# Graph message passing with layernorm, edge matmul and scatter-add by source

A Trainium2 kernel in raw Bass, and a series of changes to it. Each change is traced through the code, then its result is given.

The sync queue copies `x` into `out` in 125 chunks over five semaphores and loads the weights, while the pool queue gathers source and destination rows of each 128-edge tile into `xg` and later adds result rows from `ring` into `out`. The vector and scalar engines normalise each tile in place in `xg`, with its statistics in two-bank buffers and a Newton step on the reciprocal deviation, and the tensor engine transposes it and multiplies it by weights split into high and low float32r parts. Messages of two or three neighbouring tiles are summed per source by matmuls with the equality matrix `same`, and duplicate sources inside a group are sent to spare rows past `N`. The vector, scalar and tensor engines each run their own software-pipelined loop over `step`, partly unrolled and partly in `Fori`, and semaphore counts such as `agg_done` and `scattered` order the engines.

## The reference

~~~python
import numpy as np
import jax
import jax.numpy as jnp
def _softmax(x, axis=-1):
    return jax.nn.softmax(x, axis=axis)
def _gelu(x):
    return jax.nn.gelu(x, approximate=True)
def _silu(x):
    return jax.nn.silu(x)
def _sigmoid(x):
    return jax.nn.sigmoid(x)
def _layernorm(x, axis=-1, eps=1e-05):
    m = jnp.mean(x, axis=axis, keepdims=True)
    v = jnp.var(x, axis=axis, keepdims=True)
    return (x - m) / jnp.sqrt(v + eps)
def _scatter_add(tgt, idx, src, axis=0):
    return tgt.at[idx].add(src)
def _segment_sum(src, seg, n):
    return jax.ops.segment_sum(src, seg, n)
kernel_name = 'mk_gnn_preln_d1_gnn_r64_dbebd1'
def setup_inputs(seed: int=0):
    np.random.seed(seed)
    _w = jnp.asarray
    def _rec_inputs():
        import jax
        import jax.numpy as jnp
        _gk = jax.random.key(seed)
        x = -8.776e-05 + 1 * jax.random.normal(jax.random.fold_in(_gk, 1), (50000, 512), jnp.float32)
        src = jax.random.randint(jax.random.fold_in(_gk, 2), (12500,), 0, 50000, jnp.int32)
        dst = jnp.minimum((50000 * jax.random.uniform(jax.random.fold_in(_gk, 3), (12500,)) ** 2.0).astype(jnp.int32), 49999)
        _o = jnp.argsort(dst, stable=True)
        src = src[_o]
        dst = dst[_o]
        return (x, src, dst)
    x, src, dst = _rec_inputs()
    def _L0_gnn_setup():
        import jax, jax.numpy as jnp
        import numpy as np
        N_NODES = 10000
        N_EDGES = 2500
        D_FEAT = 512
        OUT_CH = 512
        key = jax.random.key(seed)
        k1, k2, k3, k4 = jax.random.split(key, 4)
        x = jax.random.normal(k1, (N_NODES, D_FEAT), dtype=jnp.float32)
        edge_index = jax.random.randint(k2, (N_EDGES, 2), 0, N_NODES, dtype=jnp.int64)
        W = jax.random.normal(k3, (OUT_CH, 2 * D_FEAT), dtype=jnp.float32) / np.sqrt(2 * D_FEAT)
        b = jax.random.normal(k4, (OUT_CH,), dtype=jnp.float32) * 0.01
        return {'x': x, 'edge_index': edge_index, 'num_local_nodes': N_NODES, 'W': W, 'b': b}
    _L0_gnn_all = _L0_gnn_setup()
    _L0_gnn_in = {k: v for k, v in _L0_gnn_all.items() if k in ('W', 'b')}
    del _L0_gnn_all
    return {'x': x, 'src': src, 'dst': dst, 'L0_gnn_W': _L0_gnn_in['W'], 'L0_gnn_b': _L0_gnn_in['b']}
def reference(x, src, dst, L0_gnn_W, L0_gnn_b):
    import jax
    import jax.numpy as jnp
    def _L0_gnn_ref(x, edge_index, num_local_nodes, W, b):
        import jax, jax.numpy as jnp
        import numpy as np
        N_NODES = 10000
        N_EDGES = 2500
        D_FEAT = 512
        OUT_CH = 512
        src = edge_index[:, 0]
        tgt = edge_index[:, 1]
        x_i = x[src]
        x_j = x[tgt]
        x_ij = jnp.concatenate([x_i, x_j], axis=1)
        m_ij = jax.nn.relu(x_ij @ W.T + b)
        out = jax.ops.segment_sum(m_ij, src, num_segments=num_local_nodes)
        return out
    edge_index_t = jnp.stack([src, dst], axis=1)
    h = jnp.maximum(_layernorm(x, axis=-1), 0.0)
    x = x + _L0_gnn_ref(h, edge_index_t, 50000, L0_gnn_W, L0_gnn_b)
    return x
_drawn_inputs = setup_inputs
def setup_inputs(seed=0):
    import zlib
    import numpy as np
    out = dict(_drawn_inputs(seed))
    spreads = {}
    factors = {'L0_gnn_b': 8.0}
    for name, (base, spread) in spreads.items():
        noise = np.random.default_rng([zlib.crc32(name.encode()), seed]).standard_normal(out[name].shape)
        drawn = base * np.exp(spread * noise) if base else spread * noise
        out[name] = jnp.asarray(drawn.astype(out[name].dtype))
    for name, factor in factors.items():
        out[name] = (out[name] * factor).astype(out[name].dtype)
    return out
~~~

## The kernel

This version passes the check below.

~~~python
import concourse.bass as bass
from concourse import mybir
from contextlib import ExitStack
def gnn_message_passing_kernel(
    nc: bass.Bass,
    x: bass.AP,
    node_cols: bass.AP,
    src_rows: bass.AP,
    w_chunks: bass.AP,
    bias: bass.AP,
    out: bass.AP,
):
    F32 = mybir.dt.float32
    F32R = mybir.dt.float32r
    I32 = mybir.dt.int32
    ALU = mybir.AluOpType
    ACT = mybir.ActivationFunctionType
    P = 128
    N, D = x.shape
    TILES = node_cols.shape[1] // 2
    OUT = bias.shape[1]
    SIDES = 2
    KD = D // P
    K = SIDES * KD
    EPS = 1e-5
    TRIPLES = 12
    FIRST3 = TILES - 2 - 3 * TRIPLES
    GROUPS = ([(f, 2) for f in range(0, FIRST3, 2)] + [(f, 3) for f in range(FIRST3, TILES - 2, 3)]
              + [(TILES - 2, 2)])
    W_LOADS = 4
    W_FIRST = 2
    XS = 8
    RAMP = 4
    RING = 52
    FIRST_ADD = 56
    ROWS = 4
    LANES = 32
    COPY_RUNS = 16
    COPY_ROWS = COPY_RUNS * 25
    COPIES = N // COPY_ROWS
    COPY_SLOTS = 5
    COPY_AHEAD = 3
    SMALL_ROUNDS = 2
    SMALL_PIECE = 5 * D * 4
    assert N % COPY_ROWS == 0 and COPIES % COPY_SLOTS == 0 and TILES % 8 == 2 and RING % 8 == 4 and OUT == D and D == 512
    assert FIRST_ADD <= RING + 4 <= TILES - 12 and FIRST3 >= RING + 4 and FIRST3 % 2 == 0 and TRIPLES % 2 == 0
    ctx = ExitStack()
    with ctx:
        def sb(name, shape, dt):
            return ctx.enter_context(nc.sbuf_tensor(name, shape, dt))
        def ps(name, shape):
            return ctx.enter_context(nc.psum_tensor(name, shape, F32))
        def sem(name):
            return ctx.enter_context(nc.semaphore(name))
        w_hi = sb("w_hi", [P, K, OUT], F32R)
        w_lo = sb("w_lo", [P, K, OUT], F32R)
        bias_bc = sb("bias_bc", [P, OUT], F32)
        node_i = sb("node_i", [P, 2 * TILES], I32)
        src_f = sb("src_f", [P, TILES], F32)
        spare_i = sb("spare_i", [P, 3], I32)
        spare_f = sb("spare_f", [P, 3], F32)
        to_spare = sb("to_spare", [P, TILES], F32)
        identity = sb("identity", [P, P], F32)
        earlier = sb("earlier", [P, 3 * P], F32)
        eps = sb("eps", [P, 1], F32)
        warm = sb("warm", [P, 1], F32)
        add_i = sb("add_i", [P, TILES], I32)
        xg = sb("xg", [P, XS, SIDES, D], F32)
        stats = sb("stats", [P, 2, SIDES, 6], F32)
        mean_var = sb("mean_var", [P, 2, SIDES, 2], F32)
        std = sb("std", [P, 2, SIDES], F32)
        rough = sb("rough", [P, 2, SIDES], F32)
        newton = sb("newton", [P, 2, 3, SIDES], F32)
        rstd = sb("rstd", [P, 2, SIDES], F32)
        neg_mean = sb("neg_mean", [P, 2, SIDES], F32)
        ht_hi = sb("ht_hi", [P, 2, SIDES, KD * P], F32R)
        ht_lo = sb("ht_lo", [P, 2, SIDES, KD * P], F32R)
        row_lanes = sb("row_lanes", [P, ROWS, 2 * P], I32)
        src_row = sb("src_row", [P, 3 * P], I32)
        same = sb("same", [P, 6, P], F32R)
        found = sb("found", [P, 3 * P], F32)
        count = sb("count", [P, 2], F32)
        move = sb("move", [P, 2], F32)
        zb = sb("zb", [P, OUT], F32)
        m_hi = sb("m_hi", [P, 3, OUT], F32R)
        m_lo = sb("m_lo", [P, 3, OUT], F32R)
        ring = sb("ring", [P, RING, OUT], F32)
        ht_ps = [[ps(f"ht_ps{b}{s}", [P, KD * P]) for s in range(SIDES)] for b in range(2)]
        z_ps = [ps(f"z_ps{b}", [P, OUT]) for b in range(2)]
        agg_ps = [ps(f"agg_ps{b}", [P, OUT]) for b in range(2)]
        nodes_loaded = sem("nodes_loaded")
        w_loaded = [sem(f"w_loaded{n}") for n in range(W_LOADS)]
        bias_loaded = sem("bias_loaded")
        copied = [sem(f"copied{j}") for j in range(COPY_SLOTS)]
        consts = sem("consts")
        eps_made = sem("eps_made")
        spare_made = sem("spare_made")
        x_arrived = [sem(f"x_arrived{b}") for b in range(XS)]
        first_arrived = [sem(f"first_arrived{s}") for s in range(SIDES)]
        first_mean = sem("first_mean")
        first_std = sem("first_std")
        first_rstd = sem("first_rstd")
        lanes_made = sem("lanes_made")
        row_arrived = [sem(f"row_arrived{b}") for b in range(ROWS)]
        row_spread = sem("row_spread")
        scattered = sem("scattered")
        src_cast = sem("src_cast")
        w_hi_ready = sem("w_hi_ready")
        w_lo_ready = sem("w_lo_ready")
        stats_done = sem("stats_done")
        var_ready = sem("var_ready")
        std_ready = sem("std_ready")
        rstd_done = sem("rstd_done")
        mean_ready = sem("mean_ready")
        centred = sem("centred")
        h_ready = sem("h_ready")
        transposed = sem("transposed")
        hi_ready = sem("hi_ready")
        lo_ready = sem("lo_ready")
        mm_done = sem("mm_done")
        biased = sem("biased")
        mhi_ready = sem("mhi_ready")
        mlo_ready = sem("mlo_ready")
        same_ready = sem("same_ready")
        counted = sem("counted")
        moved = sem("moved")
        add_ready = sem("add_ready")
        agg_done = sem("agg_done")
        ring_filled = sem("ring_filled")
        last_filled = sem("last_filled")
        def place(t, b):
            if not isinstance(t, int) or t < FIRST3:
                return b, t - b, 2
            if t >= TILES - 2:
                return 1 - b, t - b, 2
            pos = (t - FIRST3) % 3
            return pos, t - pos, 3
        def sums_before(t, b):
            pos, first, size = place(t, b)
            if isinstance(t, int) and first == 0:
                return 0
            last = place(first - 1, 1)[2] if isinstance(t, int) else 2
            return first - last + min(pos + 1, last)
        block = ctx.enter_context(nc.Block(no_gpsimd_drain=True))
        @block.sync
        def _(sp):
            sp.dma_start(node_i[:, :], node_cols).then_inc(nodes_loaded, 16)
            out_runs = out[0:N, :].rearrange("(c a b) d -> c a (b d)", a=COPY_RUNS, c=COPIES)
            x_runs = x.rearrange("(c a b) d -> c a (b d)", a=COPY_RUNS, c=COPIES)
            sp.dma_start(out_runs[0], x_runs[0], max_dma_last_dim=SMALL_PIECE).then_inc(copied[0], 16)
            w_of = w_chunks.rearrange("p (k o) -> p k o", o=OUT)
            for n in range(W_LOADS):
                if n == 2:
                    for side in range(SIDES):
                        sp.wait_ge(first_arrived[side], 16)
                ks = slice(n * K // W_LOADS, (n + 1) * K // W_LOADS)
                sp.dma_start(ring[:, ks, :], w_of[:, ks, :]).then_inc(w_loaded[n], 16)
            sp.dma_start(bias_bc[:, :], bias.to_broadcast([P, OUT])).then_inc(bias_loaded, 16)
            rounds = COPIES // COPY_SLOTS
            def copy(n, j, piece=None):
                if j >= COPY_AHEAD:
                    sp.wait_ge(copied[j - COPY_AHEAD], 16 * (n + 1))
                elif not (isinstance(n, int) and n == 0):
                    sp.wait_ge(copied[j - COPY_AHEAD + COPY_SLOTS], 16 * n)
                sp.dma_start(out_runs[COPY_SLOTS * n + j], x_runs[COPY_SLOTS * n + j], max_dma_last_dim=piece
                             ).then_inc(copied[j], 16)
            for n in range(SMALL_ROUNDS):
                for j in range(0 if n else 1, COPY_SLOTS):
                    copy(n, j, SMALL_PIECE)
            with sp.Fori(SMALL_ROUNDS, rounds) as n:
                for j in range(COPY_SLOTS):
                    copy(n, j)
            sp.wait_ge(scattered, 16 * TILES)
        @block.gpsimd
        def _(pool):
            def gather_side(t, s):
                b = t % XS
                if s == 0 and t >= RAMP:
                    pool.wait_ge(transposed, SIDES * (max(t - XS, (t - RAMP + 1) // 2) + 1))
                if t == 0 and s == 0:
                    pool.wait_ge(nodes_loaded, 16)
                column = s * TILES + t
                nc.gpsimd.indirect_dma_start(
                    out=xg[:, b, s, :], out_offset=None, in_=x,
                    in_offset=bass.IndirectOffsetOnAxis(ap=node_i[:, column:column + 1], axis=0),
                    bounds_check=last_node, oob_is_err=False
                ).then_inc(first_arrived[s] if t == 0 else x_arrived[b], 16)
            def add(group):
                first, size = GROUPS[group]
                if group == 0:
                    for j in range(COPY_SLOTS):
                        pool.wait_ge(copied[j], 16 * (COPIES // COPY_SLOTS))
                else:
                    pool.wait_ge(scattered, 16 * first)
                if group < len(GROUPS) - 1:
                    pool.wait_ge(add_ready, first + size)
                for t in range(first, first + size):
                    if group == len(GROUPS) - 1:
                        pool.wait_ge(add_ready, t + 1)
                    if t == TILES - 1:
                        pool.wait_ge(last_filled, 1)
                    else:
                        pool.wait_ge(ring_filled, t + 1)
                    nc.gpsimd.indirect_dma_start(
                        out=out, out_offset=bass.IndirectOffsetOnAxis(ap=add_i[:, t:t + 1], axis=0),
                        in_=ring[:, t % RING, :], in_offset=None, bounds_check=last_row,
                        compute_op=ALU.add).then_inc(scattered, 16)
            nc.gpsimd.memset(row_lanes[:, :, :], 0).then_inc(lanes_made, 1)
            last_node = pool.to_reg(N - 1)
            last_row = pool.to_reg(N + 3 * P - 1)
            nc.gpsimd.iota(spare_i[:, :], pattern=[[P, 3]], base=N, channel_multiplier=1).then_inc(spare_made, 1)
            nc.gpsimd.memset(eps[:, :], EPS).then_inc(eps_made, 1)
            pool.wait_ge(consts, 2)
            nc.gpsimd.affine_select(out=identity[:, :], in_=identity[:, :], compare_op=ALU.not_equal, fill=1.0,
                                    base=0, pattern=[[-1, P]], channel_multiplier=1).then_inc(consts, 1)
            nc.gpsimd.affine_select(out=earlier[:, 2 * P:], in_=earlier[:, 2 * P:], compare_op=ALU.is_gt,
                                    fill=0.0, base=0, pattern=[[-1, P]], channel_multiplier=1
                                    ).then_inc(consts, 1)
            for t in range(FIRST_ADD):
                for s in range(SIDES):
                    gather_side(t, s)
            gathered = SIDES * FIRST_ADD
            for group, (first, size) in enumerate(GROUPS):
                add(group)
                if size == 3:
                    wanted = gathered + 3
                else:
                    wanted = SIDES * FIRST_ADD + 2 + min(group, 2) + group * 17 // 8
                while gathered < min(wanted, SIDES * TILES):
                    gather_side(gathered // SIDES, gathered % SIDES)
                    gathered += 1
        @block.vector
        def _(dve):
            def statistics(t, m):
                b = m % 2
                dve.wait_ge(x_arrived[m], 4 * (t - m) + (0 if m == 0 else 32))
                for s in range(SIDES):
                    nc.vector.bn_stats(stats[:, b, s, :], xg[:, m, s, :]).then_inc(stats_done, 1)
            def aggregate(t, b):
                if isinstance(t, int):
                    dve.wait_ge(stats_done, SIDES * (t + 1))
                for s in range(SIDES):
                    nc.vector.bn_aggr(mean_var[:, b, s, :], stats[:, b, s, :]).then_inc(var_ready, 1)
                dve.wait_ge(var_ready, SIDES * (t + 1))
                nc.vector.tensor_scalar(neg_mean[:, b, :], mean_var[:, b, :, 0], -1.0, None, ALU.mult
                                        ).then_inc(mean_ready, 1)
            def scales(t, b):
                dve.wait_ge(std_ready, t + 1)
                nc.vector.reciprocal(rough[:, b, :], std[:, b, :]).then_inc(rstd_done, 1)
                dve.wait_ge(rstd_done, 5 * t + 1)
                nc.vector.scalar_tensor_tensor(out=newton[:, b, 0, :], in0=mean_var[:, b, :, 1], scalar=EPS,
                                               in1=rough[:, b, :], op0=ALU.add, op1=ALU.mult
                                               ).then_inc(rstd_done, 1)
                dve.wait_ge(rstd_done, 5 * t + 2)
                nc.vector.tensor_tensor(newton[:, b, 1, :], newton[:, b, 0, :], rough[:, b, :], ALU.mult
                                        ).then_inc(rstd_done, 1)
                dve.wait_ge(rstd_done, 5 * t + 3)
                nc.vector.tensor_scalar(newton[:, b, 2, :], newton[:, b, 1, :], -0.5, 1.5, ALU.mult, ALU.add
                                        ).then_inc(rstd_done, 1)
                dve.wait_ge(rstd_done, 5 * t + 4)
                nc.vector.tensor_tensor(rstd[:, b, :], newton[:, b, 2, :], rough[:, b, :], ALU.mult
                                        ).then_inc(rstd_done, 1)
            def low_parts(t, b):
                for s in range(SIDES):
                    dve.wait_ge(hi_ready, SIDES * t + s + 1)
                    nc.vector.tensor_tensor(ht_lo[:, b, s, :], ht_ps[b][s][:, :], ht_hi[:, b, s, :].bitcast(F32),
                                            ALU.subtract).then_inc(lo_ready, 1)
            def add_bias(t, b):
                dve.wait_ge(mm_done, t + 1)
                if not isinstance(t, int):
                    dve.wait_ge(stats_done, SIDES * (t + 4))
                nc.vector.tensor_tensor(zb[:, :], z_ps[b][:, :], bias_bc[:, :], ALU.add).then_inc(biased, 1)
            def same_source(t, m):
                b = m % 2
                pos, first, size = place(t, b)
                if size == 3:
                    if b == 0 or pos == 0:
                        dve.wait_ge(row_arrived[m // 2], 2 * (t - m) + 16)
                    nc.vector.stream_shuffle(src_row[:, pos * P:(pos + 1) * P], row_lanes[:, m // 2, b * P:(b + 1) * P],
                                             [0] * LANES).then_inc(row_spread, 1)
                    dve.wait_ge(row_spread, t + 1)
                elif isinstance(t, int) and t == TILES - 2:
                    dve.wait_ge(row_arrived[m // 2], 2 * (t - m) + 16)
                    for half in range(2):
                        nc.vector.stream_shuffle(src_row[:, half * P:(half + 1) * P],
                                                 row_lanes[:, m // 2, (1 - half) * P:(2 - half) * P], [0] * LANES
                                                 ).then_inc(row_spread, 1)
                    dve.wait_ge(row_spread, t + 2)
                elif b == 0:
                    dve.wait_ge(row_arrived[m // 2], 2 * (t - m) + 16)
                    nc.vector.stream_shuffle(src_row[:, 0:2 * P], row_lanes[:, m // 2, :], [0] * LANES
                                             ).then_inc(row_spread, 2)
                    dve.wait_ge(row_spread, t + 2)
                if not (isinstance(t, int) and t < 2):
                    dve.wait_ge(agg_done, sums_before(t, b))
                width = (pos + 1) * P
                block = pos * (pos + 1) // 2
                row = src_row[:, 0:width]
                mine = src_f[:, bass.ds(t, 1)]
                nc.vector.tensor_scalar(same[:, block:block + pos + 1, :].rearrange("p a j -> p (a j)"), row, mine,
                                        None, ALU.is_equal).then_inc(same_ready, 1)
                nc.vector.scalar_tensor_tensor(out=found[:, 0:width], in0=row, scalar=mine,
                                               in1=earlier[:, 3 * P - width:], op0=ALU.is_equal, op1=ALU.mult,
                                               accum_out=count[:, b:b + 1]).then_inc(counted, 1)
            def lanes(t, b):
                dve.wait_ge(counted, t + 1)
                nc.vector.scalar_tensor_tensor(out=move[:, b:b + 1], in0=count[:, b:b + 1], scalar=0.5,
                                               in1=to_spare[:, bass.ds(t, 1)], op0=ALU.is_gt, op1=ALU.mult
                                               ).then_inc(moved, 1)
                dve.wait_ge(moved, t + 1)
                nc.vector.tensor_tensor(add_i[:, bass.ds(t, 1)], move[:, b:b + 1], src_f[:, bass.ds(t, 1)],
                                        ALU.add).then_inc(add_ready, 1)
            def message_low(t, b):
                pos = place(t, b)[0]
                dve.wait_ge(mhi_ready, t + 1)
                nc.vector.scalar_tensor_tensor(out=m_lo[:, pos, :], in0=zb[:, :], scalar=0.0,
                                               in1=m_hi[:, pos, :].bitcast(F32), op0=ALU.max, op1=ALU.subtract
                                               ).then_inc(mlo_ready, 1)
            def step(s, m):
                b = m % 2
                def has(d):
                    return not isinstance(s, int) or 0 <= s + d < TILES
                if has(2):
                    statistics(s + 2, (m + 2) % XS)
                if has(-1):
                    add_bias(s - 1, 1 - b)
                if has(2):
                    aggregate(s + 2, b)
                if has(-1):
                    same_source(s - 1, (m - 1) % XS)
                if isinstance(s, int) and s == 0:
                    low_parts(1, 1)
                if has(2):
                    scales(s + 2, b)
                if has(1) and not (isinstance(s, int) and s == 0):
                    low_parts(s + 1, 1 - b)
                if has(-1):
                    message_low(s - 1, 1 - b)
                    lanes(s - 1, 1 - b)
            nc.vector.memset(identity[:, :], 0.0).then_inc(consts, 1)
            nc.vector.memset(earlier[:, :], 1.0).then_inc(consts, 1)
            dve.wait_ge(nodes_loaded, 16)
            dve.wait_ge(spare_made, 1)
            nc.vector.tensor_copy(src_f[:, :], node_i[:, 0:TILES]).then_inc(src_cast, 1)
            nc.vector.tensor_copy(spare_f[:, :], spare_i[:, :]).then_inc(src_cast, 1)
            dve.wait_ge(src_cast, 2)
            for b in range(2):
                nc.vector.scalar_tensor_tensor(out=to_spare[:, b:FIRST3:2], in0=src_f[:, b:FIRST3:2], scalar=-1.0,
                                               in1=spare_f[:, b:b + 1].to_broadcast([P, FIRST3 // 2]),
                                               op0=ALU.mult, op1=ALU.add).then_inc(src_cast, 1)
            for b in range(3):
                nc.vector.scalar_tensor_tensor(out=to_spare[:, FIRST3 + b:TILES - 2:3],
                                               in0=src_f[:, FIRST3 + b:TILES - 2:3], scalar=-1.0,
                                               in1=spare_f[:, b:b + 1].to_broadcast([P, TRIPLES]),
                                               op0=ALU.mult, op1=ALU.add).then_inc(src_cast, 1)
            nc.vector.scalar_tensor_tensor(out=to_spare[:, TILES - 2:], in0=src_f[:, TILES - 2:], scalar=-1.0,
                                           in1=spare_f[:, 0:2], op0=ALU.mult, op1=ALU.add).then_inc(src_cast, 1)
            def w_low_parts(first, end):
                for k in range(first, end):
                    dve.wait_ge(w_hi_ready, k + 1)
                    nc.vector.tensor_tensor(w_lo[:, k, :], ring[:, k, :], w_hi[:, k, :].bitcast(F32),
                                            ALU.subtract).then_inc(w_lo_ready, 1)
            def first_moments(s, mean_sem):
                dve.wait_ge(first_arrived[s], 16)
                nc.vector.bn_stats(stats[:, 0, s, :], xg[:, 0, s, :]).then_inc(stats_done, 1)
                dve.wait_ge(stats_done, s + 1)
                nc.vector.bn_aggr(mean_var[:, 0, s, :], stats[:, 0, s, :]).then_inc(var_ready, 1)
                dve.wait_ge(var_ready, s + 1)
                nc.vector.tensor_scalar(neg_mean[:, 0, s:s + 1], mean_var[:, 0, s, 0:1], -1.0, None, ALU.mult
                                        ).then_inc(mean_sem, 1)
            def first_scale(s, std_sem, rstd_sem):
                near = rough[:, 0, s:s + 1]
                dve.wait_ge(std_sem, 1)
                nc.vector.reciprocal(near, std[:, 0, s:s + 1]).then_inc(rstd_sem, 1)
                dve.wait_ge(rstd_sem, 1)
                nc.vector.scalar_tensor_tensor(out=newton[:, 0, 0, s:s + 1], in0=mean_var[:, 0, s, 1:2], scalar=EPS,
                                               in1=near, op0=ALU.add, op1=ALU.mult).then_inc(rstd_sem, 1)
                dve.wait_ge(rstd_sem, 2)
                nc.vector.tensor_tensor(newton[:, 0, 1, s:s + 1], newton[:, 0, 0, s:s + 1], near, ALU.mult
                                        ).then_inc(rstd_sem, 1)
                dve.wait_ge(rstd_sem, 3)
                nc.vector.tensor_scalar(newton[:, 0, 2, s:s + 1], newton[:, 0, 1, s:s + 1], -0.5, 1.5, ALU.mult,
                                        ALU.add).then_inc(rstd_sem, 1)
                dve.wait_ge(rstd_sem, 4)
                nc.vector.tensor_tensor(rstd[:, 0, s:s + 1], newton[:, 0, 2, s:s + 1], near, ALU.mult
                                        ).then_inc(rstd_sem, 1)
            def first_low_part(s):
                dve.wait_ge(hi_ready, s + 1)
                nc.vector.tensor_tensor(ht_lo[:, 0, s, :], ht_ps[0][s][:, :], ht_hi[:, 0, s, :].bitcast(F32),
                                        ALU.subtract).then_inc(lo_ready, 1)
            w_low_parts(0, W_FIRST)
            first_moments(0, first_mean)
            first_scale(0, first_std, first_rstd)
            first_moments(1, mean_ready)
            first_scale(1, std_ready, rstd_done)
            first_low_part(0)
            w_low_parts(W_FIRST, KD)
            first_low_part(1)
            statistics(1, 1)
            aggregate(1, 1)
            w_low_parts(KD, K)
            scales(1, 1)
            dve.wait_ge(bias_loaded, 16)
            dve.wait_ge(consts, 4)
            dve.wait_ge(src_cast, 8)
            for s in range(0, 3):
                step(s, s)
            rounds = (FIRST3 - 2) // XS
            with dve.Fori(3, 3 + XS * (rounds - 1) + 1, XS) as s:
                for d in range(XS):
                    step(s + d, (3 + d) % XS)
            for s in range(3 + XS * rounds, TILES + 1):
                step(s, s % XS)
            dve.wait_ge(agg_done, TILES)
            nc.vector.tensor_copy(ring[:, (TILES - 1) % RING, :], agg_ps[0][:, :]).then_inc(last_filled, 1)
        @block.scalar
        def _(act):
            def load_row(t, slot):
                act.dma_start(row_lanes[0::LANES, slot, :],
                              src_rows[0:1, bass.ds(t * P, 2 * P)].to_broadcast([P // LANES, 2 * P])
                              ).then_inc(row_arrived[slot], 16)
            def w_high_parts(first, end):
                for k in range(first, end):
                    if k % (K // W_LOADS) == 0:
                        act.wait_ge(w_loaded[k // (K // W_LOADS)], 16)
                    nc.scalar.copy(w_hi[:, k, :], ring[:, k, :]).then_inc(w_hi_ready, 1)
            def high_parts(t, b):
                for s in range(SIDES):
                    act.wait_ge(transposed, SIDES * t + s + 1)
                    if s == 0 and not (isinstance(t, int) and t < 2):
                        act.wait_ge(mm_done, t - 1)
                    nc.scalar.copy(ht_hi[:, b, s, :], ht_ps[b][s][:, :]).then_inc(hi_ready, 1)
            def centre(t, m):
                b = m % 2
                act.wait_ge(mean_ready, t + 1)
                for s in range(SIDES):
                    nc.scalar.activation(xg[:, m, s, :], xg[:, m, s, :], ACT.Relu, bias=neg_mean[:, b, s:s + 1]
                                         ).then_inc(centred, 1)
            def divide(t, m):
                b = m % 2
                act.wait_ge(rstd_done, 5 * (t + 1))
                for s in range(SIDES):
                    act.wait_ge(centred, SIDES * t + s + 1)
                    nc.scalar.activation(xg[:, m, s, :], xg[:, m, s, :], ACT.Copy, scale=rstd[:, b, s:s + 1]
                                         ).then_inc(h_ready, 1)
            def deviation(t, b):
                act.wait_ge(var_ready, SIDES * (t + 1))
                nc.scalar.activation(std[:, b, :], mean_var[:, b, :, 1], ACT.Sqrt, bias=eps[:, :]
                                     ).then_inc(std_ready, 1)
            def message_high(t, b):
                act.wait_ge(biased, t + 1)
                if not (isinstance(t, int) and t < 2):
                    act.wait_ge(agg_done, sums_before(t, b))
                nc.scalar.activation(m_hi[:, place(t, b)[0], :], zb[:, :], ACT.Relu).then_inc(mhi_ready, 1)
            def store_sum(t, bank, again):
                act.wait_ge(agg_done, t + 1)
                slot = t - RING if again else t
                nc.scalar.copy(ring[:, bass.ds(slot, 1), :].rearrange("p a o -> p (a o)"), agg_ps[bank][:, :]
                               ).then_inc(ring_filled, 1)
            def store_pair(t, again):
                if again:
                    act.wait_ge(scattered, 16 * (t - RING) + 32)
                for b in range(2):
                    store_sum(t + b, b, again)
            def step(s, m, again=False):
                b = m % 2
                def has(d):
                    return not isinstance(s, int) or 0 <= s + d < TILES
                triple = isinstance(s, int) and FIRST3 <= s - 4 < TILES - 2 and (s - 4 - FIRST3) % 3 == 0
                if triple:
                    act.wait_ge(scattered, 16 * (s - 1 - RING))
                    store_sum(s - 4, 0, True)
                    store_sum(s - 3, 1, True)
                    if s == TILES - 1:
                        store_sum(s - 2, 0, True)
                if has(1):
                    high_parts(s + 1, 1 - b)
                if has(-1):
                    message_high(s - 1, 1 - b)
                if has(2):
                    deviation(s + 2, b)
                    centre(s + 2, (m + 2) % XS)
                if triple and s < TILES - 1:
                    store_sum(s - 2, 0, True)
                if b and has(-3) and place(s - 3, 0)[2] == 2:
                    store_pair(s - 3, again)
                if b and has(-3) and has(2 * ROWS - 2):
                    act.wait_ge(counted, s - 1)
                    load_row(s + 2 * ROWS - 3, (m - 3) % XS // 2)
                if has(2):
                    divide(s + 2, (m + 2) % XS)
            act.wait_ge(lanes_made, 1)
            for pair in range(ROWS):
                load_row(2 * pair, pair)
            act.wait_ge(eps_made, 1)
            nc.scalar.activation(warm[:, :], eps[:, :], ACT.Sqrt)
            w_high_parts(0, W_FIRST)
            def first_centre(s, mean_sem, std_sem):
                act.wait_ge(var_ready, s + 1)
                nc.scalar.activation(std[:, 0, s:s + 1], mean_var[:, 0, s, 1:2], ACT.Sqrt, bias=eps[:, :]
                                     ).then_inc(std_sem, 1)
                act.wait_ge(mean_sem, 1)
                nc.scalar.activation(xg[:, 0, s, :], xg[:, 0, s, :], ACT.Relu, bias=neg_mean[:, 0, s:s + 1]
                                     ).then_inc(centred, 1)
            def first_divide(s, rstd_sem):
                act.wait_ge(rstd_sem, 5)
                act.wait_ge(centred, s + 1)
                nc.scalar.activation(xg[:, 0, s, :], xg[:, 0, s, :], ACT.Copy, scale=rstd[:, 0, s:s + 1]
                                     ).then_inc(h_ready, 1)
            def first_high_part(s):
                act.wait_ge(transposed, s + 1)
                nc.scalar.copy(ht_hi[:, 0, s, :], ht_ps[0][s][:, :]).then_inc(hi_ready, 1)
            first_centre(0, first_mean, first_std)
            first_divide(0, first_rstd)
            first_centre(1, mean_ready, std_ready)
            first_high_part(0)
            first_divide(1, rstd_done)
            w_high_parts(W_FIRST, KD)
            first_high_part(1)
            w_high_parts(KD, K)
            deviation(1, 1)
            centre(1, 1)
            divide(1, 1)
            for s in range(0, 3):
                step(s, s)
            with act.Fori(3, RING - XS, XS) as s:
                for d in range(XS):
                    step(s + d, (3 + d) % XS)
            for s in range(RING - 1, RING + 3):
                step(s, s % XS)
            rounds = (FIRST3 - RING - 2) // XS
            if rounds:
                with act.Fori(RING + 3, RING + 3 + XS * (rounds - 1) + 1, XS) as s:
                    for d in range(XS):
                        step(s + d, (RING + 3 + d) % XS, again=True)
            for s in range(RING + 3 + XS * rounds, TILES):
                step(s, s % XS, again=True)
            act.wait_ge(scattered, 16 * (TILES - RING))
            store_sum(TILES - 2, 1, True)
            step(TILES, TILES % XS, again=True)
        @block.tensor
        def _(pe):
            def transposes(t, m):
                b = m % 2
                for s in range(SIDES):
                    pe.wait_ge(h_ready, SIDES * t + s + 1)
                    if not (isinstance(t, int) and t < 2):
                        pe.wait_ge(lo_ready, SIDES * (t - 2) + s + 1)
                    for k in range(KD):
                        last = nc.tensor.transpose(ht_ps[b][s][:, k * P:(k + 1) * P],
                                                   xg[:, m, s, k * P:(k + 1) * P], identity[:, :])
                    last.then_inc(transposed, 1)
            def products(t, b, sides=(0, 1)):
                if not (isinstance(t, int) and t < 2):
                    pe.wait_ge(biased, t - 1)
                for s in sides:
                    pe.wait_ge(lo_ready, SIDES * t + s + 1)
                    for k in range(KD):
                        if isinstance(t, int) and t == 0:
                            pe.wait_ge(w_lo_ready, s * KD + k + 1)
                        hi = ht_hi[:, b, s, k * P:(k + 1) * P]
                        lo = ht_lo[:, b, s, k * P:(k + 1) * P]
                        c = s * KD + k
                        nc.tensor.matmul(z_ps[b][:, :], hi, w_hi[:, c, :], start=(c == 0), stop=False)
                        nc.tensor.matmul(z_ps[b][:, :], hi, w_lo[:, c, :], start=False, stop=False)
                        last = nc.tensor.matmul(z_ps[b][:, :], lo, w_hi[:, c, :], start=False, stop=(c == K - 1))
                if sides[-1] == 1:
                    last.then_inc(mm_done, 1)
            def sum_of(bank, terms):
                for n, (blk, pos) in enumerate(terms):
                    nc.tensor.matmul(agg_ps[bank][:, :], same[:, blk, :], m_hi[:, pos, :], start=(n == 0), stop=False)
                    last = nc.tensor.matmul(agg_ps[bank][:, :], same[:, blk, :], m_lo[:, pos, :], start=False,
                                            stop=(n == len(terms) - 1))
                last.then_inc(agg_done, 1)
            def sums_of_pair(t):
                pe.wait_ge(same_ready, t + 2)
                if not isinstance(t, int) or t >= 2:
                    pe.wait_ge(ring_filled, t)
                pe.wait_ge(mlo_ready, t + 2)
                sum_of(0, ((0, 0), (1, 1)))
                sum_of(1, ((2, 1),))
            def first_sums_of_triple(t):
                pe.wait_ge(same_ready, t + 3)
                pe.wait_ge(ring_filled, t)
                pe.wait_ge(mlo_ready, t + 3)
                sum_of(0, ((0, 0), (1, 1), (3, 2)))
                sum_of(1, ((2, 1), (4, 2)))
            def last_sum_of_triple(t):
                pe.wait_ge(ring_filled, t + 1)
                sum_of(0, ((5, 2),))
            def first_of_last_pair(t):
                pe.wait_ge(same_ready, t + 1)
                pe.wait_ge(ring_filled, t)
                pe.wait_ge(mlo_ready, t + 1)
                sum_of(1, ((2, 1),))
                nc.tensor.matmul(agg_ps[0][:, :], same[:, 1, :], m_hi[:, 1, :], start=True, stop=False)
                nc.tensor.matmul(agg_ps[0][:, :], same[:, 1, :], m_lo[:, 1, :], start=False, stop=False)
            def second_of_last_pair(t):
                pe.wait_ge(same_ready, t + 1)
                pe.wait_ge(mhi_ready, t + 1)
                nc.tensor.matmul(agg_ps[0][:, :], same[:, 0, :], m_hi[:, 0, :], start=False, stop=False)
                pe.wait_ge(mlo_ready, t + 1)
                nc.tensor.matmul(agg_ps[0][:, :], same[:, 0, :], m_lo[:, 0, :], start=False, stop=True
                                 ).then_inc(agg_done, 1)
            def step(s, m, pair=None, triple=None, rest=None):
                b = m % 2
                def has(d):
                    return not isinstance(s, int) or 0 <= s + d < TILES
                if has(1):
                    transposes(s + 1, (m + 1) % XS)
                if rest:
                    last_sum_of_triple(s - 4)
                if has(0):
                    products(s, b)
                if pair:
                    sums_of_pair(s - 2)
                if triple:
                    first_sums_of_triple(s - 3)
            pe.wait_ge(consts, 4)
            transposes(0, 0)
            products(0, 0)
            transposes(1, 1)
            products(1, 1, (0,))
            transposes(2, 2)
            products(1, 1, (1,))
            step(2, 2, pair=True)
            rounds = (FIRST3 - 2) // XS
            with pe.Fori(3, 3 + XS * (rounds - 1) + 1, XS) as s:
                for d in range(XS):
                    step(s + d, (3 + d) % XS, pair=d % 2 == 1)
            for s in range(3 + XS * rounds, TILES - 1):
                in_triples = FIRST3 < s
                step(s, s % XS, pair=s % 2 == 0 and s <= FIRST3,
                     triple=in_triples and s > FIRST3 + 2 and (s - FIRST3) % 3 == 0,
                     rest=in_triples and s > FIRST3 + 3 and (s - FIRST3) % 3 == 1)
            last_sum_of_triple(TILES - 5)
            products(TILES - 1, 1, (0,))
            first_of_last_pair(TILES - 2)
            products(TILES - 1, 1, (1,))
            second_of_last_pair(TILES - 1)
def kernel(x, src, dst, L0_gnn_W, L0_gnn_b):
    import numpy as np
    import concourse.bacc as bacc
    from concourse import mybir as mb
    from concourse.bass_utils import run_bass_kernel_spmd
    x, src, dst, w, b = (np.asarray(a) for a in (x, src, dst, L0_gnn_W, L0_gnn_b))
    n, d = x.shape
    edges = src.shape[0]
    tiles = -(-edges // 128)
    pad = tiles * 128 - edges
    src_pad = np.concatenate([src, np.full(pad, n, src.dtype)]).reshape(tiles, 128)
    dst_pad = np.concatenate([dst, np.full(pad, 0, dst.dtype)]).reshape(tiles, 128)
    arrays = {
        "x": np.ascontiguousarray(x),
        "node_cols": np.ascontiguousarray(np.concatenate([src_pad.T, dst_pad.T], axis=1)),
        "src_rows": np.ascontiguousarray(src_pad.reshape(1, -1)),
        "w_chunks": np.ascontiguousarray(w.T.reshape(-1, 128, w.shape[0]).transpose(1, 0, 2).reshape(128, -1)),
        "bias": np.ascontiguousarray(b.reshape(1, -1)),
    }
    nc = bacc.Bacc("TRN2", target_bir_lowering=False, num_devices=1, dynamic_dma_scratch_size=8192)
    args = [nc.dram_tensor(name, a.shape, mb.dt.from_np(a.dtype), kind="ExternalInput").ap()
            for name, a in arrays.items()]
    out = nc.dram_tensor("out", (n + 384, d), mb.dt.float32, kind="ExternalOutput").ap()
    gnn_message_passing_kernel(nc, *args, out)
    result = run_bass_kernel_spmd(nc, [arrays], core_ids=[0])
    return result.results[0]["out"][:n]
~~~

## The check

Each version is built for the chip and then run in the instruction-level simulator with its race detector on. The run must end, and the outputs must be finite and agree with the reference within bounds. A version can fail by a data race (a PSUM bank conflict among them), a semaphore race, a deadlock, NaN or inf, wrong values, a read of memory that it has not written, or a refusal by the build. The simulator fills memory that was never written with NaN and refuses most reads of bytes that still belong to an earlier tile.

## Change 1, to the kernel above

~~~diff
--- before.py
+++ after.py
@@ -145,9 +145,6 @@
         @block.sync
         def _(sp):
             sp.dma_start(node_i[:, :], node_cols).then_inc(nodes_loaded, 16)
-            out_runs = out[0:N, :].rearrange("(c a b) d -> c a (b d)", a=COPY_RUNS, c=COPIES)
-            x_runs = x.rearrange("(c a b) d -> c a (b d)", a=COPY_RUNS, c=COPIES)
-            sp.dma_start(out_runs[0], x_runs[0], max_dma_last_dim=SMALL_PIECE).then_inc(copied[0], 16)
             w_of = w_chunks.rearrange("p (k o) -> p k o", o=OUT)
             for n in range(W_LOADS):
                 if n == 2:
@@ -156,6 +153,8 @@
                 ks = slice(n * K // W_LOADS, (n + 1) * K // W_LOADS)
                 sp.dma_start(ring[:, ks, :], w_of[:, ks, :]).then_inc(w_loaded[n], 16)
             sp.dma_start(bias_bc[:, :], bias.to_broadcast([P, OUT])).then_inc(bias_loaded, 16)
+            out_runs = out[0:N, :].rearrange("(c a b) d -> c a (b d)", a=COPY_RUNS, c=COPIES)
+            x_runs = x.rearrange("(c a b) d -> c a (b d)", a=COPY_RUNS, c=COPIES)
             rounds = COPIES // COPY_SLOTS
             def copy(n, j, piece=None):
                 if j >= COPY_AHEAD:
@@ -165,7 +164,7 @@
                 sp.dma_start(out_runs[COPY_SLOTS * n + j], x_runs[COPY_SLOTS * n + j], max_dma_last_dim=piece
                              ).then_inc(copied[j], 16)
             for n in range(SMALL_ROUNDS):
-                for j in range(0 if n else 1, COPY_SLOTS):
+                for j in range(COPY_SLOTS):
                     copy(n, j, SMALL_PIECE)
             with sp.Fori(SMALL_ROUNDS, rounds) as n:
                 for j in range(COPY_SLOTS):
~~~

The first copy to `out` moves from ahead of the weight loads into the ordinary copy loop, whose first round now starts at slot 0. Two things are to be checked: whether each chunk of `out_runs` is written once, with `copied[0]` reaching exactly the count `add` awaits, and whether the gathers behind `first_arrived` can complete with no copy yet issued.

The unrolled rounds take `COPY_SLOTS * n + j` over 0 to 9, and `sp.Fori(SMALL_ROUNDS, rounds)` with `rounds` = 125 // 5 = 25 takes 10 to 124. Each of the 125 chunks is written once, and each `copied[j]` receives 25 × 16 = 400, the count `add` awaits in group 0.

Intermediate counts are exact too. `copy(n, 3)` awaits `copied[0]` at 16(n + 1) and `copy(n, 4)` awaits `copied[1]`, before round n + 1 uses those slots; `copy(n, 0)`, `copy(n, 1)` and `copy(n, 2)` await slots 2, 3 and 4 at 16n before those slots are reused. One copy is in flight per semaphore, so every count names one copy.

The gathers of tile 0 await `nodes_loaded`, raised by the queue's first transfer, and the pool's earlier `pool.wait_ge(consts, 2)`, met by two vector memsets that wait for nothing. They read `x` and `node_i`, and no copy semaphore stands in front of them. `sp.wait_ge(first_arrived[side], 16)` is therefore met before any copy is issued.

Verdict: it passes the check.

Result: the version passed the check.

## Change 2, on top of change 1

~~~diff
--- before.py
+++ after.py
@@ -23,7 +23,7 @@
     KD = D // P
     K = SIDES * KD
     EPS = 1e-5
-    TRIPLES = 12
+    TRIPLES = 10
     FIRST3 = TILES - 2 - 3 * TRIPLES
     GROUPS = ([(f, 2) for f in range(0, FIRST3, 2)] + [(f, 3) for f in range(FIRST3, TILES - 2, 3)]
               + [(TILES - 2, 2)])
@@ -43,7 +43,7 @@
     SMALL_ROUNDS = 2
     SMALL_PIECE = 5 * D * 4
     assert N % COPY_ROWS == 0 and COPIES % COPY_SLOTS == 0 and TILES % 8 == 2 and RING % 8 == 4 and OUT == D and D == 512
-    assert FIRST_ADD <= RING + 4 <= TILES - 12 and FIRST3 >= RING + 4 and FIRST3 % 2 == 0 and TRIPLES % 2 == 0
+    assert FIRST_ADD <= RING + 4 <= TILES - 12 and FIRST3 >= RING + 12 and FIRST3 % 2 == 0 and TRIPLES % 2 == 0
     ctx = ExitStack()
     with ctx:
         def sb(name, shape, dt):
@@ -141,7 +141,7 @@
                 return 0
             last = place(first - 1, 1)[2] if isinstance(t, int) else 2
             return first - last + min(pos + 1, last)
-        block = ctx.enter_context(nc.Block(no_gpsimd_drain=True))
+        block = ctx.enter_context(nc.Block())
         @block.sync
         def _(sp):
             sp.dma_start(node_i[:, :], node_cols).then_inc(nodes_loaded, 16)
@@ -209,6 +209,8 @@
             last_row = pool.to_reg(N + 3 * P - 1)
             nc.gpsimd.iota(spare_i[:, :], pattern=[[P, 3]], base=N, channel_multiplier=1).then_inc(spare_made, 1)
             nc.gpsimd.memset(eps[:, :], EPS).then_inc(eps_made, 1)
+            nc.gpsimd.memset(identity[:, :], 0.0).then_inc(consts, 1)
+            nc.gpsimd.memset(earlier[:, :], 1.0).then_inc(consts, 1)
             pool.wait_ge(consts, 2)
             nc.gpsimd.affine_select(out=identity[:, :], in_=identity[:, :], compare_op=ALU.not_equal, fill=1.0,
                                     base=0, pattern=[[-1, P]], channel_multiplier=1).then_inc(consts, 1)
@@ -266,8 +268,6 @@
                                             ALU.subtract).then_inc(lo_ready, 1)
             def add_bias(t, b):
                 dve.wait_ge(mm_done, t + 1)
-                if not isinstance(t, int):
-                    dve.wait_ge(stats_done, SIDES * (t + 4))
                 nc.vector.tensor_tensor(zb[:, :], z_ps[b][:, :], bias_bc[:, :], ALU.add).then_inc(biased, 1)
             def same_source(t, m):
                 b = m % 2
@@ -319,14 +319,15 @@
                 b = m % 2
                 def has(d):
                     return not isinstance(s, int) or 0 <= s + d < TILES
-                if has(2):
-                    statistics(s + 2, (m + 2) % XS)
                 if has(-1):
                     add_bias(s - 1, 1 - b)
                 if has(2):
-                    aggregate(s + 2, b)
+                    statistics(s + 2, (m + 2) % XS)
+                    dve.wait_ge(stats_done, SIDES * (s + 3))
                 if has(-1):
                     same_source(s - 1, (m - 1) % XS)
+                if has(2):
+                    aggregate(s + 2, b)
                 if isinstance(s, int) and s == 0:
                     low_parts(1, 1)
                 if has(2):
@@ -336,8 +337,6 @@
                 if has(-1):
                     message_low(s - 1, 1 - b)
                     lanes(s - 1, 1 - b)
-            nc.vector.memset(identity[:, :], 0.0).then_inc(consts, 1)
-            nc.vector.memset(earlier[:, :], 1.0).then_inc(consts, 1)
             dve.wait_ge(nodes_loaded, 16)
             dve.wait_ge(spare_made, 1)
             nc.vector.tensor_copy(src_f[:, :], node_i[:, 0:TILES]).then_inc(src_cast, 1)
@@ -528,10 +527,9 @@
             for s in range(RING - 1, RING + 3):
                 step(s, s % XS)
             rounds = (FIRST3 - RING - 2) // XS
-            if rounds:
-                with act.Fori(RING + 3, RING + 3 + XS * (rounds - 1) + 1, XS) as s:
-                    for d in range(XS):
-                        step(s + d, (RING + 3 + d) % XS, again=True)
+            with act.Fori(RING + 3, RING + 3 + XS * (rounds - 1) + 1, XS) as s:
+                for d in range(XS):
+                    step(s + d, (RING + 3 + d) % XS, again=True)
             for s in range(RING + 3 + XS * rounds, TILES):
                 step(s, s % XS, again=True)
             act.wait_ge(scattered, 16 * (TILES - RING))
~~~

The change cuts `TRIPLES` to 10, moves two memsets to the pool, restores the default block drain, and reorders the vector `step` around one `stats_done` wait. Two things are to be checked: whether `same_source` ahead of `aggregate` leaves no circular wait through `agg_done` and `var_ready`, and whether the scalar `Fori` after `RING + 3` overwrites `ring` slots only after their adds finish.

For a pair tile from 2 on and below `FIRST3`, `sums_before(t, b)` is t − 1, so vector step s awaits `agg_done` of s − 2 in `same_source`. That count comes from `sums_of_pair(first - 2)` in tensor step `first`, which is s − 1 or s − 2. It needs `same_ready` and `mlo_ready` at `first`, raised in vector step `first`, and `ring_filled` at `first` − 2, raised in scalar step `first` − 1. Triples and the last pair likewise draw on steps up to s − 1. The delayed `var_ready` of tile s + 2 feeds `deviation(s + 2, b)` in scalar step s. The wait looks only backwards, so no circle forms; `dve.wait_ge(stats_done, SIDES * (s + 3))` already orders `bn_aggr` after `bn_stats`.

With `FIRST3` = 66, `rounds` is (66 − 52 − 2) // 8 = 1, covering scalar steps 55 to 62. `store_pair` runs for tiles 52, 54, 56 and 58 into slots 0 to 7, awaiting `scattered` at 32, 64, 96 and 128. `pool.wait_ge(scattered, 16 * first)` keeps the next group unissued until the current one has landed, so each count proves both adds of its pair finished reading `ring`. The first triple step, s = 70, asks for 16 × 17 = 272, a count inside the pair 16 and 17, but scalar step 69 has already used tile 71, whose side-1 gather the pool issues after group 14 and so after waiting for `scattered` at 16 × 28 = 448.

Verdict: it passes the check.

Result: the version passed the check.

## Change 3, on top of change 1

~~~diff
--- before.py
+++ after.py
@@ -225,6 +225,8 @@
                     wanted = gathered + 3
                 else:
                     wanted = SIDES * FIRST_ADD + 2 + min(group, 2) + group * 17 // 8
+                if gathered < SIDES * TILES and size == 2:
+                    pool.wait_ge(scattered, 16 * (first + 1))
                 while gathered < min(wanted, SIDES * TILES):
                     gather_side(gathered // SIDES, gathered % SIDES)
                     gathered += 1
~~~

After the adds of a two-tile group, the pool now waits for `scattered` to reach `16 * (first + 1)` before issuing further gathers. Two things are to be checked: whether that count is always reachable from adds already issued, without needing a gather queued behind the wait, and whether nothing after it relies on a particular one of the group's two adds having landed.

For group 0, `add` issues the indirect adds of tiles 0 and 1, each with `.then_inc(scattered, 16)`, and only then does the pool meet `pool.wait_ge(scattered, 16 * (first + 1))`, which asks for 16. The two adds supply 32, and the gathers in the `while` stand behind the wait without feeding it. The count is reachable, so there is no deadlock.

Nothing orders the two adds: between them `add` awaits `ring_filled` for the second tile, not `scattered`. The Trainium skill, "DMA: Bandwidth & Descriptors", says two transfers in flight on one semaphore can fill a count together, so reaching it does not identify a landed transfer. The value 16 can follow either add, or shares of both. Every two-tile group with gathers left repeats this, since it starts at 16 × `first` and ends at 16 × (`first` + 2).

What follows are gathers from `x` into `xg`, and the next `add` waits for the full 16 × its own `first`, so a chip's output would not be harmed. The check nevertheless counts a wait that either of two increments can meet as a semaphore race.

Verdict: it fails with a semaphore race.

Result: the version failed with a semaphore race.

~~~text
SemaphoreRace: Pool (I-321) waits for semaphore $133 scattered >= 16, which can be met by Pool (I-317) (incremented it to 16) and also by Pool (I-319) (incremented it to 32): on hardware the wait may pass after either.
~~~

## Change 4, on top of change 2

~~~diff
--- before.py
+++ after.py
@@ -323,11 +323,9 @@
                     add_bias(s - 1, 1 - b)
                 if has(2):
                     statistics(s + 2, (m + 2) % XS)
-                    dve.wait_ge(stats_done, SIDES * (s + 3))
+                    aggregate(s + 2, b)
                 if has(-1):
                     same_source(s - 1, (m - 1) % XS)
-                if has(2):
-                    aggregate(s + 2, b)
                 if isinstance(s, int) and s == 0:
                     low_parts(1, 1)
                 if has(2):
~~~

The vector `step` drops its own `stats_done` wait and calls `aggregate` directly after `statistics`, ahead of `same_source`. Two things are to be checked: whether each `bn_aggr`, in unrolled and `Fori` steps alike, reads `stats` only after the `bn_stats` that wrote it has completed, and whether `mean_var` and `neg_mean` are overwritten only after the scalar engine has read the values for tile `s`.

`statistics` awaits only `x_arrived[m]`, then issues two `bn_stats` into `stats[:, b, s, :]`, each raising `stats_done`. `aggregate` guards its `bn_aggr` with `if isinstance(t, int):`, so the wait exists in unrolled steps alone. In `dve.Fori(3, ...)` the index is not an int. The version it starts from covered this with `dve.wait_ge(stats_done, SIDES * (s + 3))`, which this diff deletes, and its `add_bias` awaits only `mm_done`. From the first loop step, s = 3, `bn_aggr` reads `stats[:, 1, 0, :]` with no wait after the write.

The Trainium skill, "VectorE: DVE Perf Modes", says the drain between vector instructions does not make a same-engine read after a write safe. It reports an intervening op removing the fault in its measured cases, and side 1's `bn_stats` does intervene for side 0, but the check demands the missing synchronisation.

`low_parts(s, ...)` in vector step s − 1 awaits `hi_ready` at 2s + 2, behind `transposed`, `h_ready` and `centred` of tile s, and `scales` has awaited `std_ready`. The overwrite of `mean_var` and `neg_mean` is ordered; the read of `stats` is a data race.

Verdict: it fails with a data race.

Result: the version failed with a data race.

~~~text
RaceCondition: Single-core race (core 0)
READ(stats) without proper synchronization with prior op WRITE(stats) which is DVE instruction #95, but this READ is only synchronized with DVE instructions through #92.
Prior Instruction I-916 : DVE BNStats wait:S[x_arrived5]>=R[DVE_tmp_913] out=[dt.float32@stats_set+12:[[24, 128], [1, 6]]] in=[dt.float32@xg_set+5120:[[8192, 128], [1, 512]]]  update:S[stats_done]++1
Current Instruction I-918 : DVE BNStatsAggregate out=[dt.float32@mean_var_set+4:[[8, 128], [1, 2]]] in=[dt.float32@stats_set+12:[[24, 128], [1, 6]]]  update:S[var_ready]++1
~~~
